# A change to a kernel

A Trainium2 kernel in Tile. Each change is traced through the code before it is run; then its result is given, and at the end why.

## The inputs

From the reference program:

~~~python
kernel_name = 'mk_gnn_preln_d1_gnn_r16_5f8bbf'
~~~

The reference program's inputs, by name, type and shape:

~~~text
x: float32 [6250, 256]
src: int32 [100000]
dst: int32 [100000]
L0_gnn_W1_self: float32 [256, 512]
L0_gnn_W1_neigh: float32 [256, 512]
L0_gnn_b1: float32 [512]
L0_gnn_W2_pool: float32 [512, 512]
L0_gnn_b2_pool: float32 [512]
L0_gnn_W2_self: float32 [512, 512]
L0_gnn_W2_neigh: float32 [512, 512]
L0_gnn_b2: float32 [512]
L0_gnn_W3_neigh: float32 [512, 512]
L0_gnn_b3: float32 [512]
L0_gnn_W4_self: float32 [512, 512]
L0_gnn_W4_neigh: float32 [512, 512]
L0_gnn_b4: float32 [512]
L0_gnn_W_fc: float32 [512, 256]
L0_gnn_b_fc: float32 [256]
~~~

## The kernel

This version passes the check below. Parts that the changes do not touch are left out, as marked.

~~~python
import math
from contextlib import ExitStack, nullcontext
import concourse.bass as bass
import concourse.tile as tile
from concourse import mybir
from concourse.masks import make_identity
from concourse._compat import with_exitstack
F32 = mybir.dt.float32
BF16 = mybir.dt.bfloat16
F16 = mybir.dt.float16
F8 = mybir.dt.float8e4
F32R = mybir.dt.float32r
# ... lines 13 to 16 left out
PSUM = bass.MemoryType.PSUM
DRAM = bass.MemoryType.DRAM
P = 128
EPS = 1e-5
PAD = 8191
G = 4
# ... lines 23 to 29 stand in the diff
EARLY_AT = 310
def _edges_below(n, E, N):
# ... lines 32 to 64 left out
):
    nc = tc.nc
    N, FI = x.shape
    E = src.shape[0]
    FH = W1_self.shape[1]
    FO = W_fc.shape[1]
    NT = (N + P - 1) // P
    NFULL = N // P
    NREM = N - NFULL * P
    NP = NT * P
    T = (E + P - 1) // P
    EP = T * P
    KI = FI // P
    KH = FH // P
    LG = 7
# ... lines 80 to 90 left out
    JC = g_of[HUB[0]][0] * G // P
# ... lines 92 to 96 left out
    for d in range(NT):
        m, s = _edges_below(d * P, E, N)
        m1, s1 = _edges_below((d + 1) * P, E, N)
        lo, hi = max(0.0, m - s) if d else 0.0, m1 + s1
        bl = [b for b in range(NB) if offs[b + 1] > lo and (offs[b] < hi or b == 0)]
        if d == NT - 1 and NB - 1 not in bl:
# ... lines 103 to 114 stand in the diff
    nrow = 0
    for w0, w1_ in ((0, NW1), (NW1, NW)):
        for k in range(k_of[w0]):
            n = sum(1 for w in range(w0, w1_) if k_of[w] > k)
            spans.append((nrow, w0, n, k))
            for i in range(n):
                row_of[w0 + i, k] = nrow + i
            nrow += n
        nrow += -nrow % P
    RB = nrow // P
# ... lines 125 to 131 stand in the diff
    tab_a = dram.tile([H4, P, NT, P // 2], BF16, name="tab_a")
    xq = dram.tile([NP, FO], F32, name="xq")
    assert all(tb % 2 == 0 for tb in BLOCKS)
# ... lines 135 to 143 left out
    stash_k = dram.tile([P, 3, RB * P], F32, name="stash_k")
# ... lines 145 to 163 left out
    ident_b = const.tile([P, P], BF16, name="ident_b")
    nc.vector.tensor_copy(ident_b, ident)
    ident_r = const.tile([P, P], F32R, name="ident_r")
# ... lines 167 to 171 left out
    iota_b = const.tile([P, P], BF16, name="iota_bf")
    nc.gpsimd.iota(iota_b, pattern=[[1, P]], base=0, channel_multiplier=0,
                   allow_small_or_imprecise_dtypes=True)
    iota_w = const.tile([P, NT * WIN], F16, name="iota_w")
    nc.gpsimd.iota(iota_w, pattern=[[1, NT * WIN]], base=0, channel_multiplier=0,
                   allow_small_or_imprecise_dtypes=True)
    pidx = const.tile([P, 1], F32, name="pidxf")
    nc.gpsimd.iota(pidx, pattern=[[0, 1]], base=0, channel_multiplier=1,
                   allow_small_or_imprecise_dtypes=True)
    one = const.tile([P, 1], F32, name="onef")
    nc.vector.memset(one, 1.0)
    root = const.tile([P, 1], F32, name="root")
    nc.scalar.activation(root, one, AF.Sqrt)
# ... lines 185 to 191 stand in the diff
    npair = sum(g1 - g0 + 1 for g0, g1 in g_of)
    M = const.tile([P, npair], F32, name="M")
    m_at = []
    at = 0
# ... lines 196 to 205 left out
    def bank(pool, tag, name, shape=None, bufs=None):
        t = pool.tile([P, FH], F32, tag=one_tag.get(id(pool), tag), name=name, **({"bufs": bufs} if bufs else {}))
        if shape is None:
            return t
        n = math.prod(shape)
# ... lines 211 to 217 stand in the diff
            nc.scalar.dma_start(wl, w[m * P : (m + 1) * P, :])
            wT = wp.tile([P, k_n, P], F32, name="wT", bufs=1)
            pt = bank(pst, "pt", "pt_w", (k_n, P))
            for k in range(k_n):
                nc.tensor.transpose(pt[:, k, :], wl[:, k * P : (k + 1) * P], ident)
            for _ in range(lag):
                yield
            nc.scalar.copy(wT, pt)
            pm = bank(psm, "pm", "pm_w", (rhs.shape[2],))
            for k in range(k_n):
                nc.tensor.matmul(pm, wT[:, k, :], rhs[:, k, :],
# ... lines 229 to 235 stand in the diff
        for k in range(KH):
            nc.tensor.matmul(pm, b[:, k : k + 1].to_broadcast([P, P]), rhs[:, k, :],
                             start=(k == 0), stop=(k == KH - 1))
        nc.scalar.copy(put, pm)
# ... lines 240 to 256 left out
    def halves(v, F, put):
        hi, lo = put[:, :F], put[:, F:]
        nc.scalar.copy(hi, v)
        nc.vector.tensor_sub(lo, v, hi.bitcast(F32))
    def merged(*lists):
        keyed = [((i + 1.0) / len(l), n, i, f) for n, l in enumerate(lists)
                 for i, f in enumerate(l)]
        return [f for _, _, _, f in sorted(keyed, key=lambda v: v[:3])]
# ... lines 265 to 285 stand in the diff
                    if k == 0:
                        hold[0] = bank(psb, "pb", "pb", (NT * WIN,))
                    nc.tensor.matmul(hold[0], hots[0], hots[1], start=(k == 0),
                                     stop=(k == k_of[w] - 1))
                    if k == k_of[w] - 1:
                        c = (w % WT) * WIN
                        nc.vector.tensor_reduce(most[:, w : w + 1], hold[0], AX.X, ALU.max)
                        nc.scalar.copy(A[:, :, c : c + WIN],
                                       hold[0].rearrange("p (s c) -> p s c", c=WIN),
                                       saturate=True)
                        if w % WT == WT - 1:
# ... lines 297 to 324 stand in the diff
                    held["pb"] = bank(psb, "pb", "pb", (2 * NT, WIN2))
                pb = held["pb"]
                nc.tensor.matmul(pb[:, i * NT : (i + 1) * NT, :].rearrange("p s c -> p (s c)"),
                                 held["hs", v // 4][:, v % 4, :], held.pop(("hm", v)),
                                 start=True, stop=True)
                def copy(pb=pb):
                    c = (v - 1) * WIN2
                    nc.scalar.copy(
                        A[:, :, c : c + 2 * WIN2].rearrange("p s (i c) -> p i s c", c=WIN2),
                        pb.rearrange("p (i s) c -> p i s c", s=NT), saturate=True)
                    if v == WT2 - 1:
# ... lines 336 to 342 stand in the diff
                if i == 1:
                    for f in copies[:2]:
# ... lines 345 to 351 left out
    LOOK = 4
    class Hub:
        def __init__(self, work=(), look=LOOK):
# ... lines 355 to 369 left out
        def rest(self):
            at = set(self.hot_at[: self.hot])
            return [(None if i in at else w[0], w[1])
                    for i, w in enumerate(self.work) if i >= self.done]
        def advance(self, to):
            while self.done < min(to, len(self.work)):
# ... lines 376 to 380 left out
                self.work[self.done][1]()
                self.done += 1
    ended = []
# ... lines 384 to 392 stand in the diff
        hot = {}
        pair = []
# ... lines 395 to 406 stand in the diff
        for j in range(j0, j0 + ahead):
            one_hot(j)
        for g in range(g_of[h][0], NG):
            pg = bank(psg, "pg", "pg", (2 * F if wide else F + counts,))
            n = min(G, T - g * G)
            for k in range(n):
                j = g * G + k
                X = ring[:, j % deep, :]
                gather(j)
                if j + ahead < T:
# ... lines 417 to 423 stand in the diff
                        start=(k == 0 and part == 2), stop=(k == n - 1 and part == 1),
                    )
                if counts and j == T - 1:
                    ended.append(mm)
                del hot[j]
                at = j - j0 + 1
                if at > wait:
                    hub.advance(before + math.ceil((len(hub.work) - before) * (at - wait)
                                                   / (T - j0 - wait - rest)))
# ... lines 433 to 442 left out
            for d in range(h, NT):
# ... lines 444 to 447 left out
                for half in (pg[:, :F], pg[:, F:]) if wide else (pg,):
                    if d not in acc:
                        acc[d] = pool.tile([P, F + counts], F32, name="acc", bufs=3)
# ... lines 451 to 456 left out
        while aside:
            for _ in aside.pop(0):
                pass
        for t in [t for t, _ in pair] + list(todo):
# ... lines 461 to 467 stand in the diff
                hold[0] = bank(psd, "pd", "pd", (2 * F if wide else F + extra,))
            a = block(s)
# ... lines 470 to 476 stand in the diff
                if s == own:
                    nc.tensor.matmul(hold[0], ident_r if s in halved else ident_b,
                                     z[:, part * F : (part + 1) * F], start=first, stop=False)
                nc.tensor.matmul(hold[0][:, : F + c], a, z[:, part * F : (part + 1) * F + c],
                                 start=(first and s != own),
                                 stop=(s == ss[-1] and part == order[-1]))
            if s == ss[-1]:
                done(hold[0])
        return [lambda s=s: run(s) for s in ss]
    G2 = 2
    upto2 = ctx.enter_context(ExitStack())
    ahead = upto2.enter_context(tc.tile_pool(name="ahead", bufs=1, side="right"))
    xpool = upto2.enter_context(tc.tile_pool(name="xrows", bufs=3, side="right"))
# ... lines 490 to 503 left out
    def segments():
        dstI, dstF, eqf = scratch(T, I32), scratch(T), scratch(T)
        flen, fhalf = (ahead.tile([P, 1], F32, name=n) for n in ("flenf", "fhalf"))
        flenI = ahead.tile([P, 1], I32, name="flenI")
        for b, tb in enumerate(BLOCKS):
            t0 = offs[b] // P
            for flat, put in ((sflat, srcI), (dflat, dstI)):
                tc.keep_in_program_order(nc.sync.dma_start(
                    put[:, t0 : t0 + tb],
                    flat[offs[b] : offs[b + 1]].rearrange("(p t) -> p t", t=tb),
                ))
        for _ in range(60):
            yield 1
        nc.vector.tensor_copy(dstF, dstI)
        nc.vector.tensor_tensor(same[:, 1:], dstF[:, 1:], dstF[:, : T - 1], op=ALU.is_equal)
        yield 1
        for b, tb in enumerate(BLOCKS):
            t0 = offs[b] // P
            sl_ = slice(t0, t0 + tb)
            nc.vector.memset(same[:, t0 : t0 + 1], 0.0)
            nc.vector.tensor_copy(rows_df[:, b : b + 1], dstF[:, t0 : t0 + 1])
            nc.vector.tensor_copy(rows_dl[:, b : b + 1], dstF[:, t0 + tb - 1 : t0 + tb])
            nc.vector.tensor_scalar(eqf[:, sl_], dstF[:, sl_], rows_df[:, b : b + 1], None,
                                    op0=ALU.is_equal)
            nc.vector.tensor_reduce(flen, eqf[:, sl_], AX.X, ALU.add)
            nc.vector.tensor_scalar(flen, flen, -1.0, None, op0=ALU.add)
            kept_row(b, flen, flenI, fhalf)
            nc.vector.tensor_scalar(flen, flen, float(P), float(run_at[b]), op0=ALU.mult,
                                    op1=ALU.add)
            nc.vector.tensor_add(fixI[:, b : b + 1], flen, pidx)
# ... lines 534 to 544 stand in the diff
    Wb = w1pool.tile([P, KI, FH], F32, name="Wb")
# ... lines 546 to 554 stand in the diff
    part0 = 8
    made = Hub(build(0, As[0], (sk1, mk1, 0), bpool, psb1, part0))
    with ExitStack() as pro:
        pst = pro.enter_context(tc.tile_pool(name="pst0", bufs=3, space=PSUM))
        psm = pro.enter_context(tc.tile_pool(name="psm0", bufs=3, space=PSUM))
        ep = pro.enter_context(tc.tile_pool(name="turn", bufs=1))
        lp = pro.enter_context(tc.tile_pool(name="fln", bufs=2))
        xts = []
        groups = [(i0, min(3, NT - i0)) for i0 in range(0, NT, 3)]
        def load_x(g):
            i0, n = groups[g]
            xt = lp.tile([P, 3, FI], F32, name="xt", bufs=5)[:, :n, :]
# ... lines 567 to 583 left out
        rS = ep.tile([P, JR - JC, P], I32, name="rS")
        nc.scalar.dma_start(rS, sflat[JC * P * P : EX].rearrange("(c p e) -> p c e", p=P, e=P))
# ... lines 586 to 592 stand in the diff
            for c in range(LG):
                nc.vector.bn_stats(sts[c], xts[g][:, c, :])
                if c == 0:
# ... lines 596 to 602 stand in the diff
            nc.scalar.activation(sd, sd, AF.Sqrt)
            norms[g] = mv, sd
# ... lines 605 to 609 left out
        def scaled(g):
            i0, LG = groups[g]
            xt = xts[g]
            mv, rs = norms.pop(g)
            nb = lp.tile([P, 3], F32, name="nb", bufs=3)[:, :LG]
            nc.vector.scalar_tensor_tensor(nb, mv[:, :, 0], -1.0, rs, op0=ALU.mult, op1=ALU.mult)
# ... lines 616 to 635 stand in the diff
        nc.vector.memset(later, float(T))
        for r, w0, n, k in spans:
            nc.gpsimd.iota(win_of[:, r : r + n], pattern=[[1, n]], base=w0,
                           channel_multiplier=0, allow_small_or_imprecise_dtypes=True)
# ... lines 640 to 646 left out
        def select(c):
            nc.vector.tensor_scalar(sel[c], win_of[:, sel_at[c] : sel_at[c] + sel[c].shape[1]],
                                    float(-c * P), pidx, op0=ALU.add, op1=ALU.is_equal)
        ones_b = ep.tile([P, 1], BF16, name="ones_b")
# ... lines 651 to 657 stand in the diff
                           channel_multiplier=wn, allow_small_or_imprecise_dtypes=True)
        cF = ep.tile([P, NC], F32, name="cF")
        cI = ep.tile([P, NC], I32, name="cI")
# ... lines 661 to 671 left out
        within = ep.tile([P, NC], F32, name="within")
# ... lines 673 to 729 left out
        skR = ep.tile([P, RB * P - RB1], F32, name="skf")
        mkR = ep.tile([P, RB * P - RB1], F32, name="mkf")
# ... lines 732 to 821 left out
        def tail_checks(pool):
            wrong = pool.tile([P, JR, P], BF16, name="wrongf", bufs=1)
            for c in range(JR):
                nc.vector.tensor_tensor(wrong[:, c, :], rD[:, c, :], rN[:, c, :], op=ALU.is_gt)
                yield 1
            nc.vector.tensor_reduce(bad[:, 0:1], wrong, AX.XY, ALU.max)
            yield 1
            far = wrong[:, : JR - JC, :]
            for c in range(JR - JC):
                nc.vector.tensor_tensor(
                    far[:, c, :].rearrange("p (g k) -> p g k", k=G),
                    d3[:, c, :].rearrange("p (g k) -> p g k", k=G),
                    dB[:, c * P // G : (c + 1) * P // G, None].to_broadcast([P, P // G, G]),
                    op=ALU.subtract,
                )
                yield 1
            nc.vector.tensor_scalar(dT, dT, float(NP), None, op0=ALU.is_lt)
            yield 1
            lo = g_of[H1][0] * G - JC * P
            for c in range(JR - JC):
                nc.vector.scalar_tensor_tensor(far[:, c, :], far[:, c, :], float(P), d3[:, c, :],
                                               op0=ALU.is_ge, op1=ALU.mult)
                yield 1
            nc.vector.tensor_reduce(bad[:, 2:3], far.rearrange("p c e -> p (c e)")[:, lo:],
                                    AX.X, ALU.max)
            yield 1
        w2p = ep.tile([P, KH, FH], F32, name="w2pf")
        b1c = ep.tile([P, KH], F32, name="b1c")
        b2p = ep.tile([P, FH], F32, name="b2pf")
        def later_loads():
            for t, v in ((w2p, W2_pool.rearrange("(k p) f -> p k f", p=P)),
                         (b1c, b1.rearrange("(k p) -> p k", p=P)),
                         (b2p, b2_pool.rearrange("(o f) -> o f", o=1).to_broadcast([P, FH]))):
                tc.keep_in_program_order(nc.scalar.dma_start(t, v))
# ... lines 856 to 863 stand in the diff
        W1 = RB1 // P
        def rows_of_dst(g):
# ... lines 866 to 904 left out
                check_room()
            elif g == 14:
# ... lines 907 to 914 stand in the diff
            stats(0)
            select(0)
            inverse(0)
            stats(1, lambda: scaled(0))
            for d in range(H1, NT):
# ... lines 920 to 922 left out
                for k in range(4):
                    tc.keep_in_program_order(nc.gpsimd.memset(lim[:, k, d : d + 1], float(ends[k])))
            chunks_at()
            for g in range(len(groups)):
# ... lines 927 to 944 stand in the diff
    with ExitStack() as on:
        pst = on.enter_context(tc.tile_pool(name="pst1", bufs=1, space=PSUM))
        psm = on.enter_context(tc.tile_pool(name="psm1", bufs=1, space=PSUM))
        psg = on.enter_context(tc.tile_pool(name="psg1", bufs=2, space=PSUM))
# ... lines 949 to 965 stand in the diff
                yield 1
                yield 1
                ph = bank(psm, "pm", "pm_o")
                for k in range(KI):
# ... lines 970 to 977 stand in the diff
            r = rmean[:, d : d + 1]
            nc.vector.tensor_copy(deg[:, d : d + 1], acc[:, FI : FI + 1])
            nc.vector.tensor_scalar_max(r, acc[:, FI : FI + 1], 1.0)
# ... lines 981 to 985 left out
            nc.scalar.activation(m1, acc[:, :FI], AF.Copy, scale=r)
            yield 1
            yield 1
# ... lines 989 to 1000 stand in the diff
            nc.scalar.copy(th[:, h0:, :], pt[:, h0:, :])
            nc.sync.dma_start(tab_t[d][:, h0 * P :].rearrange("p (k n) -> p k n", n=P),
                              th[:, h0:, :])
# ... lines 1004 to 1007 left out
            ph = bank(psm, "pm", "pm_hp")
# ... lines 1009 to 1014 left out
            with behind(ended):
                for k in range(KI):
# ... lines 1017 to 1037 stand in the diff
            return pool.tile([P, w], dt, name="nr%d" % next(names), bufs=1)
        names = iter(range(99))
# ... lines 1040 to 1043 left out
        nc.gpsimd.iota(diff, pattern=[[1, P]], base=0, channel_multiplier=-1,
                       allow_small_or_imprecise_dtypes=True)
# ... lines 1046 to 1125 left out
    span3 = upto3.enter_context(tc.tile_pool(name="span3", bufs=1))
# ... lines 1127 to 1139 left out
    KEPT = EARLY[0]
# ... lines 1141 to 1143 left out
    with tc.tile_pool(name="fl2c", bufs=1) as ck, ExitStack() as late:
        pst = psm = late.enter_context(tc.tile_pool(name="pst2", bufs=3, space=PSUM))
        one_tag[id(pst)] = "pw"
        psd = late.enter_context(tc.tile_pool(name="psd2", bufs=2, space=PSUM))
        psb = late.enter_context(tc.tile_pool(name="psb2", bufs=2, space=PSUM))
        psr = late.enter_context(tc.tile_pool(name="psr2", bufs=1, space=PSUM))
        usA = ck.tile([P, KI, FH], F32, name="usA")
        usB = ck.tile([P, KI, FH], F32, name="usB")
        un = ck.tile([P, KH, FH], F32, name="unf")
        skR = ck.tile([P, RB * P - RB1], F32, name="skR")
        mkR = ck.tile([P, RB * P - RB1], F32, name="mkR")
# ... lines 1155 to 1158 left out
        xmore = late.enter_context(tc.tile_pool(name="xrows2", bufs=3))
        def chains():
            for b in range(NB):
                rows = bank(pst, "pt", "rowsf", (2, P))
# ... lines 1163 to 1175 left out
        def products2(wp):
            wfc = weights[:, 14 * FH : 16 * FH].rearrange("p (k f) -> p k f", k=KH)
            nc.scalar.dma_start(wfc, W_fc.rearrange("(k p) f -> p k f", p=P))
            b1c, b2c, b3c, b4c = (load_col(wp, b, f"col{i}")
                                  for i, b in enumerate((b1, b2, b3, b4)))
            bfc = load_row(wp, b_fc, FO, "bfcf")
            B4, V, us = (weights[:, i * KH * FH : (i + 1) * KH * FH].rearrange("p (k f) -> p k f", k=KH)
# ... lines 1183 to 1197 stand in the diff
            yield from bias_rows(psm, b3c, B4, qrow, b2r)
            nc.vector.tensor_add(qrow[:, :FO], qrow[:, :FO], b4r)
        wk = late.enter_context(tc.tile_pool(name="fl2", bufs=2))
# ... lines 1201 to 1256 left out
        def total(d, b):
# ... lines 1258 to 1426 left out
        def widened(got):
            if 1 not in got:
                got[1] = early_pool[0].tile([P, BATCH, P], F32R, name="aw", bufs=4)
                nc.scalar.copy(got[1], got[0])
# ... lines 1431 to 1454 left out
        todo = []
# ... lines 1456 to 1461 left out
        copies = []
        first = [w for d in range(H1, H4)
                 for w in build_narrow(d, (skR, mkR, RB1), npool, psb, copies)]
        hub = Hub(first, 12)
# ... lines 1466 to 1474 left out
        at = 0
        for b in reversed(range(NB)):
# ... lines 1477 to 1479 left out
            for s0 in range(0, tb, G2):
                X = (xmore if at // G2 % 2 else xpool).tile([P, G2, FH], F32, name="X2")
                for k in range(G2):
# ... lines 1483 to 1509 left out
                    if at == MADE_AT:
# ... lines 1511 to 1515 left out
                        split_pool.append(
                            top.enter_context(tc.tile_pool(name="split3", bufs=1)))
# ... lines 1518 to 1575 left out
        wide = {}
        most_wide = max([s1 - s0 for _, s0, s1 in chunks if widen(s0)])
        def widened(i):
            if i < len(chunks) and widen(chunks[i][1]):
                n = chunks[i][2] - chunks[i][1]
                wide[i] = wide_pool.tile([P, most_wide, P], F32R, name="af", bufs=ahead + 2)
                nc.scalar.copy(wide[i][:, :n, :], got[i][:, :n, :])
# ... lines 1583 to 1602 left out
    with ExitStack() as on:
        psd = on.enter_context(tc.tile_pool(name="psd3", bufs=2, space=PSUM))
        psg = on.enter_context(tc.tile_pool(name="psg3", bufs=3, space=PSUM))
        psm = on.enter_context(tc.tile_pool(name="psm3", bufs=2, space=PSUM))
        one_tag[id(psm)] = "pm"
        zk = on.enter_context(tc.tile_pool(name="fz4", bufs=1, side="right"))
# ... lines 1609 to 1612 left out
        for s0, s1 in z4_kept:
            zt = zk.tile([P, s1 - s0, 2 * FO], F32R, name=f"zt{s0}", bufs=1)
            Z4.update({s: zt[:, s - s0, :] for s in range(s0, s1)})
        with tc.tile_pool(name="fl3", bufs=2) as wk:
# ... lines 1617 to 1665 left out
            sums(wk, psg, tab_r, FH, srcE, keyE, jb, H3, done3, 11, Hub(work), wait=14, todo=todo,
# ... lines 1667 to 1669 left out
        with tc.tile_pool(name="fl4", bufs=2) as wk:
# ... lines 1671 to 1711 left out
            sums(wk, psg, tab_s, FO, srcE, keyE, jb, H4, done4, 14, hub, wait=4, todo=todo,
# ... lines 1713 to 1738 left out
    N, FI = x.shape
    E = src.shape[0]
    FH = W1_self.shape[1]
    FO = W_fc.shape[1]
    NT = (N + P - 1) // P
# ... lines 1744 to 1750 left out
    KI = FI // P
    KH = FH // P
    LG = 7
    assert NT % LG == 0 and FO == FI and 2 * FO == FH and 0 < ELAST <= T
    KEY_BITS = PAD_DST.bit_length()
    const = ctx.enter_context(tc.tile_pool(name="const", bufs=1))
    dram = ctx.enter_context(tc.tile_pool(name="dram", bufs=1, space=DRAM))
    pst = ctx.enter_context(tc.tile_pool(name="pst", bufs=2, space=PSUM))
    psm = ctx.enter_context(tc.tile_pool(name="psm", bufs=4, space=PSUM))
# ... lines 1760 to 1777 left out
    nc.gpsimd.iota(diff, pattern=[[1, P]], base=0, channel_multiplier=-1,
                   allow_small_or_imprecise_dtypes=True)
    before = const.tile([P, P], F32, name="before")
    nc.vector.tensor_scalar(before, diff, 0.0, None, op0=ALU.is_gt)
    pidx = const.tile([P, 1], F32, name="pidx")
    nc.gpsimd.iota(pidx, pattern=[[0, 1]], base=0, channel_multiplier=1,
                   allow_small_or_imprecise_dtypes=True)
# ... lines 1785 to 1816 left out
        pw = psh.tile([P, 1], F32, tag="ph", name="pw")
        nc.tensor.matmul(pw, ones, nwrong, start=True, stop=True)
        passF = ep.tile([P, 1], F32, name="passF")
        nc.vector.tensor_scalar(passF, pw, 1.0, float(KEY_BITS), op0=ALU.min, op1=ALU.mult)
# ... lines 1821 to 1836 left out
                pp = psh.tile([P, 2], F32, tag="ph", name="pp")
# ... lines 1838 to 1881 left out
        part = ep.tile([P, T], I32, name="part")
# ... lines 1883 to 1894 left out
        rows = pst.tile([P, 2, P], F32, tag="pt", name="rows")
# ... lines 1896 to 1933 left out
    w2p = load_w(wbig, W2_pool, KH, FH, "w2p")
    us = wbig.tile([P, KH, FH], F32, name="us")
# ... lines 1936 to 1938 left out
    hpool = gather1.enter_context(tc.tile_pool(name="hp", bufs=2))
    with tc.tile_pool(name="ln", bufs=3) as lp:
        for g in range(NT // LG):
            xt = lp.tile([P, LG, FI], F32, name="xt")
# ... lines 1943 to 1976 left out
    def aggregate(xp, table, run, F, G, op, beside=None):
# ... lines 1978 to 1980 left out
            X = xp.tile([P, G, F], F32, name="X")
# ... lines 1982 to 2008 left out
            pc = psm.tile([P, F], F32, tag="pm", name="pc")
# ... lines 2010 to 2012 left out
                pt = pst.tile([P, F], F32, tag="pt", name="ptc")
# ... lines 2014 to 2035 left out
    def total(pool, run, i, F, bufs=6):
# ... lines 2037 to 2046 left out
        pt = pst.tile([P, k, P], F32, tag="pt", name="pt_" + name)
# ... lines 2048 to 2058 left out
                    pt = pst.tile([P, 4, P], F32, tag="pt", name="pt_h0")
# ... lines 2060 to 2063 left out
                    pm = psm.tile([P, 4, P], F32, tag="pm", name="pm_self")
# ... lines 2065 to 2080 left out
            def product(w, rhs, put):
                for m in range(KH):
                    wl = wp.tile([P, FH], F32, name="wl", bufs=3)
                    nc.scalar.dma_start(wl, w[m * P : (m + 1) * P, :])
                    wT = wp.tile([P, KH, P], F32, name="wT", bufs=2)
                    pt = pst.tile([P, KH, P], F32, tag="pt", name="pt_w")
                    for k in range(KH):
                        nc.tensor.transpose(pt[:, k, :], wl[:, k * P : (k + 1) * P], ident)
                    nc.scalar.copy(wT, pt)
                    f = rhs.shape[2]
                    pm = psm.tile([P, f], F32, tag="pm", name="pm_w")
                    for k in range(KH):
                        nc.tensor.matmul(pm, wT[:, k, :], rhs[:, k, :],
                                         start=(k == 0), stop=(k == KH - 1))
                    nc.scalar.copy(put[:, m, :], pm)
# ... lines 2096 to 2101 left out
            pq = psm.tile([P, FH], F32, tag="pm", name="pq")
            bias_rows(pq, b3c, B4)
            nc.scalar.copy(qrow, pq)
            pb = psm.tile([P, FO], F32, tag="pm", name="pb")
# ... lines 2106 to 2111 left out
            pv = psm.tile([P, FH], F32, tag="pm", name="pv")
# ... lines 2113 to 2116 left out
    HB = 8
    hist = psh.tile([P, NT], F32, tag="ph", name="hist")
# ... lines 2119 to 2133 left out
    iota_b = const.tile([P, P], BF16, name="iota_b")
    nc.gpsimd.iota(iota_b, pattern=[[1, P]], base=0, channel_multiplier=0,
                   allow_small_or_imprecise_dtypes=True)
# ... lines 2137 to 2144 left out
            ps = psh.tile([P, NT], F32, tag="ph", name="ps")
# ... lines 2146 to 2187 left out
            pm = psm.tile([P, KH, P], F32, tag="pm", name="pm_h1")
# ... lines 2189 to 2194 left out
            ph = psm.tile([P, FH], F32, tag="pm", name="pm_hp")
# ... lines 2196 to 2198 left out
            hp = wk.tile([P, FH], F32, name="hp", bufs=3)
# ... lines 2200 to 2203 left out
        pm = psm.tile([P, FH], F32, tag="pm", name="pm_ps")
# ... lines 2205 to 2214 left out
            pm = psm.tile([P, FH], F32, tag="pm", name="pm_pr")
# ... lines 2216 to 2264 left out
    shape = inputs["x"].shape
# ... lines 2266 to 2270 left out
~~~

## The check

Each version is built for the chip and then run in the instruction-level simulator with its race detector on. The run must end, and the outputs must be finite and agree with the reference within bounds. A version can fail by a data race, a semaphore race, a deadlock, NaN or inf, wrong values, a read of memory that it has not written, or a refusal by the build. The simulator fills memory that was never written with NaN and refuses most reads of bytes that still belong to an earlier tile. Tile gives a tile its slot at its first write; tiles of one tag take their slots in the order in which the code first writes them, while other ready work may be reordered; a deadlock over slots is found when the kernel is built.

## Change 1, to the kernel above

~~~diff
--- before.py
+++ after.py
@@ -23,7 +23,9 @@
 BLOCKS = (52, 100, 220, 180, 130, 100)
 Z_SIGMA = 5.0
 WIN, WIN2 = 8, 4
-HUB = (8, 20, 22)
+HUB = (12, 20, 22)
+WIDE_BUILT = 8
+UP = float(2 ** 20)
 EARLY = (8, 40)
 MADE_AT = 64
 FIRST_AT = 112
@@ -103,12 +105,13 @@
             bl.append(NB - 1)
         b_of.append((bl[0], bl[-1]))
     H1, H3, H4 = HUB
+    HB = WIDE_BUILT
     WT, WT2 = P // WIN, P // WIN2
-    NW1 = WT * H1
-    NW = NW1 + WT2 * (H4 - H1)
+    NW1 = WT * HB
+    NW = NW1 + WT2 * (H4 - HB)
     NC = 5
-    assert H1 <= H3 <= H4 and NW1 == P and NW + 1 <= NC * P
-    first_of = [w * WIN if w < NW1 else H1 * P + (w - NW1) * WIN2 for w in range(NW + 1)]
+    assert HB <= H1 <= H3 <= H4 and NW1 == P and NW + 1 <= NC * P
+    first_of = [w * WIN if w < NW1 else HB * P + (w - NW1) * WIN2 for w in range(NW + 1)]
     k_of = [math.ceil(_edges_between(lo, hi, E, N) / P) for lo, hi in zip(first_of, first_of[1:])]
     assert all(p >= q for p, q in zip(k_of[:NW1], k_of[1:NW1])) and set(k_of[NW1:]) == {1}
     row_of, spans = {}, []
@@ -125,7 +128,7 @@
     assert EX >= E + k_of[0] * P + P
     const = ctx.enter_context(tc.tile_pool(name="fconst", bufs=1))
     dram = ctx.enter_context(tc.tile_pool(name="fdram", bufs=1, space=DRAM))
-    tab_h = dram.tile([NP, 3 * FI + 4], BF16, name="tab_h")
+    tab_h = dram.tile([NP, FI + FI // 2 + 2], F32, name="tab_h")
     tab_t = dram.tile([NT, P, FH], F32, name="tab_t")
     tab_r = dram.tile([NP, 3 * FH], BF16, name="tab_r")
     tab_s = dram.tile([NP, 2 * FO], F32, name="tab_s")
@@ -185,7 +188,7 @@
     first_p = const.tile([P, P], F32, name="first_p")
     nc.vector.tensor_scalar(first_p, pidx.to_broadcast([P, P]), 0.0, None, op0=ALU.is_equal)
     LOOKS = ((0, 13), (13, 25), (25, 37), (37, NT))
-    most = const.tile([P, NW1 + len(LOOKS) * (H4 - H1)], F32, name="most")
+    most = const.tile([P, NW1 + len(LOOKS) * (H4 - HB)], F32, name="most")
     less = const.tile([P, 1], F32, name="less")
     nc.vector.memset(less, -15.0)
     lim = const.tile([1, 4, NT], F32, name="lim")
@@ -211,7 +214,7 @@
         if len(shape) == 1:
             return t[:, :n]
         return t[:, :n].rearrange("p (a b) -> p a b", b=shape[1])
-    def product(wp, pst, psm, w, rhs, put, lag=0):
+    def product(wp, pst, psm, w, rhs, put, lag=0, scale=None):
         k_n = w.shape[1] // P
         for m in range(w.shape[0] // P):
             wl = wp.tile([P, k_n * P], F32, name="wl", bufs=2)
@@ -229,7 +232,10 @@
                                  start=(k == 0), stop=(k == k_n - 1))
             for _ in range(lag):
                 yield
-            nc.scalar.copy(put[:, m, :], pm)
+            if scale is None:
+                nc.scalar.copy(put[:, m, :], pm)
+            else:
+                nc.scalar.activation(put[:, m, :], pm, AF.Copy, scale=scale)
             yield
     def bias_rows(psm, b, rhs, put, *more):
         pm = bank(psm, "pm", "pm_b", (rhs.shape[2],))
@@ -265,21 +271,35 @@
     def build(d, A, keys, pool, psb, shared=None):
         sk, mk, r0 = keys
         work = []
+        total = sum(k_of[d * WT : (d + 1) * WT])
+        four = {}
         for w in range(d * WT, (d + 1) * WT):
             hold = {}
             for k in range(k_of[w]):
                 r = row_of[w, k] - r0
                 hots = {}
                 def hot(r=r, hots=hots, i=len(work)):
-                    hots[0] = pool.tile([P, P], BF16, name="hs", bufs=LOOK + 3)
-                    if shared is not None and i >= shared and i % 2:
+                    if shared is None:
+                        if i % 4 == 0:
+                            four["ht"] = pool.tile([P, 4, P], BF16, name="ht4", bufs=2)
+                            four["hs"] = pool.tile([P, 4, P], BF16, name="hs4", bufs=3)
+                        nc.scalar.activation(four["ht"][:, i % 4, :], iota_b, AF.Abs,
+                                             bias=sk[:, r : r + 1])
+                        hots[0] = four["hs"][:, i % 4, :]
+                        if i % 4 == 3 or i == total - 1:
+                            n = i % 4 + 1
+                            nc.scalar.activation(four["hs"][:, :n, :], four["ht"][:, :n, :],
+                                                 AF.Relu, bias=one, scale=-1.0)
+                    elif i >= shared and i % 2:
+                        hots[0] = pool.tile([P, P], BF16, name="hs", bufs=LOOK + 3)
                         nc.vector.tensor_scalar(hots[0], iota_b, sk[:, r : r + 1], 0.0,
                                                 op0=ALU.add, op1=ALU.is_equal)
                     else:
+                        hots[0] = pool.tile([P, P], BF16, name="hs", bufs=LOOK + 3)
                         t = pool.tile([P, P], BF16, name="ht", bufs=3)
                         nc.scalar.activation(t, iota_b, AF.Abs, bias=sk[:, r : r + 1])
                         nc.scalar.activation(hots[0], t, AF.Relu, bias=one, scale=-1.0)
-                    hots[1] = pool.tile([P, NT * WIN], BF16, name="hm", bufs=LOOK + 3)
+                    hots[1] = bpool.tile([P, NT * WIN], BF16, name="hm", bufs=LOOK + 3)
                     nc.vector.tensor_scalar(hots[1], iota_w, mk[:, r : r + 1], None,
                                             op0=ALU.is_equal)
                 def run(k=k, w=w, hots=hots, hold=hold):
@@ -297,28 +317,31 @@
                             nc.sync.dma_start(tab_a[d], A.bitcast(BF16))
                 work.append((hot, run))
         return work
-    def build_narrow(d, keys, pool, psb, copies):
+    def build_narrow(d, keys, pool, psb, copies, A_of=None):
         sk, mk, r0 = keys
         work = []
         held = {}
         for v in range(WT2):
-            r = row_of[NW1 + (d - H1) * WT2 + v, 0] - r0
+            r = row_of[NW1 + (d - HB) * WT2 + v, 0] - r0
             def hot(r=r, v=v):
                 i = v % 4
                 if i == 0:
-                    held["ht"] = pool.tile([P, 4, P], BF16, name="ht", bufs=2)
+                    held["ht"] = pool.tile([P, 4, P], BF16, name="ht4", bufs=2)
                 nc.scalar.activation(held["ht"][:, i, :], iota_b, AF.Abs, bias=sk[:, r : r + 1])
-                hm = pool.tile([P, NT * WIN2], BF16, name="hm", bufs=16)
+                if A_of is None:
+                    hm = pool.tile([P, NT * WIN2], BF16, name="hm", bufs=16)
+                else:
+                    hm = bpool.tile([P, NT * WIN], BF16, name="hm", bufs=LOOK + 3)[:, : NT * WIN2]
                 nc.vector.tensor_scalar(hm, iota_w[:, : NT * WIN2], mk[:, r : r + 1], None,
                                         op0=ALU.is_equal)
                 held["hm", v] = hm
                 if i == 3:
-                    hs = pool.tile([P, 4, P], BF16, name="hs", bufs=5)
+                    hs = pool.tile([P, 4, P], BF16, name="hs4", bufs=5 if A_of is None else 3)
                     nc.scalar.activation(hs, held["ht"], AF.Relu, bias=one, scale=-1.0)
                     held["hs", v // 4] = hs
             def run(v=v):
                 if v == 0:
-                    held["A"] = pool.tile([P, NT, P], F8, name="A", bufs=2)
+                    held["A"] = pool.tile([P, NT, P], F8, name="A", bufs=2) if A_of is None else A_of
                 A = held["A"]
                 i = v % 2
                 if i == 0:
@@ -336,7 +359,7 @@
                         nc.scalar.dma_start(tab_a[d], A.bitcast(BF16))
                 def look(n):
                     s0, s1 = LOOKS[n]
-                    at = NW1 + len(LOOKS) * (d - H1) + n
+                    at = NW1 + len(LOOKS) * (d - HB) + n
                     many = pool.tile([P, 13, P], F8, name="many", bufs=1)
                     nc.scalar.activation(many[:, : s1 - s0, :], A[:, s0:s1, :], AF.Relu,
                                          bias=less, accum_out=most[:, at : at + 1], saturate=False)
@@ -384,9 +407,10 @@
     def behind(ins):
         return tc.issue_after(ins[0].ins) if ins else nullcontext()
     def sums(pool, psg, table, F, srcT, keyT, jb, h, done, deep, hub, wait=0, counts=0, todo=None, rest=0,
-             wide=False, aside=()):
+             wide=False, aside=(), paired=False):
         W = 3 * F + (counts and counts + 1)
-        ring = (pool.tile([P, deep, 2 * F], F32R, name="ring", bufs=1) if wide else
+        exact = wide or paired
+        ring = (pool.tile([P, deep, table.shape[1]], F32R, name="ring", bufs=1) if exact else
                 pool.tile([P, deep, W], BF16, name="ring", bufs=1))
         acc = {}
         ahead = 6
@@ -395,12 +419,12 @@
         before = hub.done
         j0 = g_of[h][0] * G
         def one_hot(j):
-            hot[j] = pool.tile([P, P], F32R if wide else BF16, name="hot", bufs=ahead + 4)
+            hot[j] = pool.tile([P, P], F32R if exact else BF16, name="hot", bufs=ahead + (3 if paired else 4))
             nc.vector.tensor_scalar(hot[j], iota_b, keyT[:, j - jb : j - jb + 1], None,
                                     op0=ALU.is_equal)
         def gather(j):
             nc.gpsimd.indirect_dma_start(
-                out=ring[:, j % deep, :].bitcast(F32) if wide else ring[:, j % deep, :],
+                out=ring[:, j % deep, :].bitcast(F32) if exact else ring[:, j % deep, :],
                 out_offset=None, in_=table,
                 in_offset=bass.IndirectOffsetOnAxis(ap=srcT[:, j - jb : j - jb + 1], axis=0),
             )
@@ -417,7 +441,13 @@
                     one_hot(j + ahead)
                 if wide:
                     nc.tensor.matmul(pg, hot[j], X, start=(k == 0), stop=(k == n - 1))
-                for part in () if wide else (2, 0, 1):
+                if paired:
+                    nc.tensor.matmul(pg[:, : F + counts], hot[j].bitcast(BF16)[:, 1::2],
+                                     X.bitcast(F16)[:, 2 * F : 3 * F + counts],
+                                     start=(k == 0), stop=False)
+                    mm = nc.tensor.matmul(pg[:, :F], hot[j], X[:, :F], start=False,
+                                          stop=(k == n - 1))
+                for part in () if exact else (2, 0, 1):
                     c = counts if part == 2 else 0
                     mm = nc.tensor.matmul(
                         pg[:, : F + c], hot[j], X[:, part * F : (part + 1) * F + c],
@@ -461,7 +491,7 @@
             for _ in t:
                 pass
         del todo[:]
-    def dense(ss, block, rows, F, psd, done, extra=0, wide=False, own=None, halved=()):
+    def dense(ss, block, rows, F, psd, done, extra=0, wide=False, own=None, halved=(), paired=False):
         hold = {}
         def run(s):
             if s == ss[0]:
@@ -470,7 +500,11 @@
             z = rows(s)
             if wide:
                 nc.tensor.matmul(hold[0], a, z, start=(s == ss[0]), stop=(s == ss[-1]))
-            order = () if wide else (1, 0) if s in halved else (2, 0, 1)
+            if paired:
+                nc.tensor.matmul(hold[0][:, : F + extra], a[1], z[1][:, : F + extra],
+                                 start=(s == ss[0]), stop=False)
+                nc.tensor.matmul(hold[0][:, :F], a[0], z[0], start=False, stop=(s == ss[-1]))
+            order = () if wide or paired else (1, 0) if s in halved else (2, 0, 1)
             for part in order:
                 c = extra if part == 2 else 0
                 first = s == ss[0] and part == order[0]
@@ -534,11 +568,12 @@
             yield 1
     layer1 = ctx.enter_context(ExitStack())
     zpool = layer1.enter_context(tc.tile_pool(name="zpool", bufs=1))
-    Z1 = zpool.tile([P, NT, 3 * FI + 4], BF16, name="Z1")
-    nc.gpsimd.memset(Z1[:, :, 3 * FI :], 1.0)
-    nc.gpsimd.iota(Z1[:, :, 3 * FI + 1], pattern=[[1, NT]], base=0, channel_multiplier=0,
+    Z1h = zpool.tile([P, NT, FI], F32R, name="Z1h")
+    Z1l = zpool.tile([P, NT, FI + 4], F16, name="Z1l")
+    nc.gpsimd.memset(Z1l[:, :, FI:], 1.0)
+    nc.gpsimd.iota(Z1l[:, :, FI + 1], pattern=[[1, NT]], base=0, channel_multiplier=0,
                    allow_small_or_imprecise_dtypes=True)
-    nc.gpsimd.iota(Z1[:, :, 3 * FI + 2], pattern=[[0, NT]], base=0, channel_multiplier=1,
+    nc.gpsimd.iota(Z1l[:, :, FI + 2], pattern=[[0, NT]], base=0, channel_multiplier=1,
                    allow_small_or_imprecise_dtypes=True)
     w1pool = layer1.enter_context(tc.tile_pool(name="w1", bufs=1))
     Wa = w1pool.tile([P, KI, FH], F32, name="Wa")
@@ -546,9 +581,13 @@
     crow = w1pool.tile([P, FH], F32, name="crow")
     srcT = w1pool.tile([P, (JR - JC) * P], I32, name="srcT")
     keyT = w1pool.tile([P, (JR - JC) * P], F32, name="keyT")
-    RB1 = -(-(max(row_of[w, k] for w in range(WT * H1) for k in range(k_of[w])) + 1) // P) * P
+    RB1 = -(-(max(row_of[w, k] for w in range(NW1) for k in range(k_of[w])) + 1) // P) * P
     sk1 = w1pool.tile([P, RB1], F32, name="sk1")
     mk1 = w1pool.tile([P, RB1], F32, name="mk1")
+    NR1 = WT2 * (H1 - HB)
+    assert all(row_of[NW1 + i, 0] == RB1 + i for i in range(NR1))
+    skR1 = w1pool.tile([P, NR1], F32, name="skf1")
+    mkR1 = w1pool.tile([P, NR1], F32, name="mkf1")
     bpool = layer1.enter_context(tc.tile_pool(name="build1", bufs=1))
     psb1 = layer1.enter_context(tc.tile_pool(name="psb1", bufs=2, space=PSUM))
     As = [bpool.tile([P, NT, P], F8, name="A0", bufs=1)]
@@ -586,7 +625,7 @@
         for g in range(3, 5):
             load_x(g)
         norms = {}
-        def stats(g, within=lambda: None, late=lambda: None):
+        def stats(g, within=lambda: None):
             i0, LG = groups[g]
             mv = lp.tile([P, 3, 2], F32, name="mv", bufs=3)[:, :LG, :]
             sts = [lp.tile([P, 6], F32, name="st", bufs=4) for _ in range(LG)]
@@ -596,7 +635,6 @@
                     within()
                 else:
                     nc.vector.bn_aggr(mv[:, c - 1, :], sts[c - 1])
-            late()
             nc.vector.bn_aggr(mv[:, LG - 1, :], sts[LG - 1])
             sd = lp.tile([P, 3], F32, name="sd", bufs=3)[:, :LG]
             nc.vector.tensor_scalar(sd, mv[:, :, 1], EPS, None, op0=ALU.add)
@@ -616,20 +654,15 @@
             for c in range(LG):
                 nc.scalar.activation(xt[:, c, :], xt[:, c, :], AF.Relu,
                                      bias=nb[:, c : c + 1], scale=rs[:, c : c + 1])
-            nc.scalar.copy(Z1[:, i0 : i0 + LG, :FI], xt)
-        def middle(g):
+            nc.scalar.activation(Z1h[:, i0 : i0 + LG, :], xt, AF.Copy, scale=UP)
+        def lower(g):
             i0, LG = groups[g]
-            nc.vector.tensor_sub(xts[g], xts[g], Z1[:, i0 : i0 + LG, :FI])
-            tc.keep_in_program_order(
-                nc.gpsimd.tensor_copy(Z1[:, i0 : i0 + LG, FI : 2 * FI], xts[g]))
-        def lowest(g):
-            i0, LG = groups[g]
-            nc.vector.tensor_sub(Z1[:, i0 : i0 + LG, 2 * FI : 3 * FI], xts[g],
-                                 Z1[:, i0 : i0 + LG, FI : 2 * FI])
-            nc.sync.dma_start(
-                tab_h[i0 * P : (i0 + LG) * P, :].rearrange("(c p) f -> p c f", p=P),
-                Z1[:, i0 : i0 + LG, :],
-            )
+            rows = tab_h[i0 * P : (i0 + LG) * P, :]
+            hi, lo = Z1h[:, i0 : i0 + LG, :], Z1l[:, i0 : i0 + LG, :]
+            nc.vector.scalar_tensor_tensor(lo[:, :, :FI], xts[g], UP, hi.bitcast(F32),
+                                           op0=ALU.mult, op1=ALU.subtract)
+            nc.sync.dma_start(rows[:, :FI].rearrange("(c p) f -> p c f", p=P), hi.bitcast(F32))
+            nc.sync.dma_start(rows[:, FI:].rearrange("(c p) f -> p c f", p=P), lo.bitcast(F32))
         win_of = ep.tile([P, RB * P], F16, name="win_of")
         nc.vector.memset(win_of, -1.0)
         later = ep.tile([1, RB * P], F16, name="later")
@@ -651,7 +684,7 @@
         nc.vector.memset(ones_b, 1.0)
         iota_n = ep.tile([P, NC * P], F16, name="iota_n")
         SN = ep.tile([P, NC, 2], F32, name="SN")
-        for c0, c1, wn, n0 in ((0, 1, WIN, 0), (1, NC, WIN2, H1 * P)):
+        for c0, c1, wn, n0 in ((0, 1, WIN, 0), (1, NC, WIN2, HB * P)):
             nc.gpsimd.iota(iota_n[:, c0 * P : c1 * P], pattern=[[wn, (c1 - c0) * P]], base=n0,
                            channel_multiplier=0, allow_small_or_imprecise_dtypes=True)
             nc.gpsimd.iota(SN[:, c0:c1, 1], pattern=[[wn * P, c1 - c0]], base=n0,
@@ -856,8 +889,8 @@
             tc.keep_in_program_order(nc.sync.dma_start(
                 rN, dflat[1 : EX + 1].rearrange("(c p e) -> p c e", p=P, e=P)))
         def products1():
-            yield from product(ep, pst, psm, W1_self, w2p, Wa, 1)
-            yield from product(ep, pst, psm, W1_neigh, w2p, Wb, 1)
+            yield from product(ep, pst, psm, W1_self, w2p, Wa, 1, 1.0 / UP)
+            yield from product(ep, pst, psm, W1_neigh, w2p, Wb, 1, 1.0 / UP)
             yield from bias_rows(psm, b1c, w2p, crow, b2p)
         steps = products1()
         pas = {}
@@ -907,8 +940,9 @@
                 tile_ofs()
             elif g == 15:
                 window_keys(skR, mkR, WIN2)
-                nc.sync.dma_start(stash_k[:, 0, RB1:], skR)
-                nc.sync.dma_start(stash_k[:, 1, RB1:], mkR)
+                for i, (v, v1) in enumerate(((skR, skR1), (mkR, mkR1))):
+                    nc.sync.dma_start(stash_k[:, i, RB1:], v)
+                    nc.gpsimd.tensor_copy(v1, v[:, :NR1])
             if g >= 13:
                 made.advance(made.done + 2)
         with tc.manual_schedule(engines={mybir.EngineType.DVE}):
@@ -927,18 +961,15 @@
                 if g + 1 < len(groups):
                     inverse(g + 1)
                 if g + 2 < len(groups):
-                    stats(g + 2, lambda: scaled(g + 1), lambda: lowest(g - 1) if g else None)
-                else:
-                    if g + 1 < len(groups):
-                        scaled(g + 1)
-                    lowest(g - 1)
+                    stats(g + 2, lambda: scaled(g + 1))
+                elif g + 1 < len(groups):
+                    scaled(g + 1)
                 if g + 5 - 1 < len(groups) and g:
                     load_x(g + 5 - 1)
-                middle(g)
+                lower(g)
                 if g >= 3:
                     next(steps, None)
                 rows_of_dst(g)
-            lowest(len(groups) - 1)
             for _ in steps:
                 pass
             tail_keys()
@@ -949,17 +980,18 @@
         psd = on.enter_context(tc.tile_pool(name="psd1", bufs=2, space=PSUM))
         wk = on.enter_context(tc.tile_pool(name="fl1", bufs=2))
         def h0_row(s):
-            return Z1[:, s, :]
+            return Z1h[:, s, :], Z1l[:, s, :]
+        def turn_h0(pt, d):
+            for k in range(KI):
+                c = slice(k * P, (k + 1) * P)
+                nc.tensor.matmul(pt[:, k, :], Z1h[:, d, c], ident_r, start=True, stop=False)
+                nc.tensor.matmul(pt[:, k, :], Z1l[:, d, c], ident_b, start=False, stop=True)
         AHEAD = NT - 12
-        own1 = {}
+        tab_o = dram.tile([NT - AHEAD, P, FH], F32, name="tab_o")
         def own_ahead():
             for d in range(AHEAD, NT):
                 pt = bank(pst, "pt", "pt_o", (2 * KI, P))
-                for k in range(KI):
-                    for part in range(3):
-                        c = part * FI + k * P
-                        nc.tensor.matmul(pt[:, k, :], Z1[:, d, c : c + P], ident_b,
-                                         start=(part == 0), stop=(part == 2))
+                turn_h0(pt, d)
                 t = wk.tile([P, KI, P], F32, name="tho", bufs=1)
                 nc.scalar.copy(t, pt[:, :KI, :])
                 nc.sync.dma_start(tab_t[d][:, : KI * P].rearrange("p (k n) -> p k n", n=P), t)
@@ -970,8 +1002,9 @@
                     nc.tensor.matmul(ph, t[:, k, :], Wa[:, k, :], start=(k == 0),
                                      stop=(k == KI - 1))
                     yield 1
-                own1[d] = wk.tile([P, FH], F32, name=f"own{d}", bufs=1)
-                nc.vector.tensor_add(own1[d], ph, crow)
+                own = wk.tile([P, FH], F32, name="own", bufs=1)
+                nc.vector.tensor_add(own, ph, crow)
+                nc.sync.dma_start(tab_o[d - AHEAD], own)
                 yield 1
                 yield 1
         def done1(d, acc):
@@ -989,12 +1022,11 @@
             yield 1
             pt = bank(pst, "pt", "pt_m", (2 * KI, P))
             h0 = KI if d >= AHEAD else 0
+            if h0:
+                own = wk.tile([P, FH], F32, name="own_l", bufs=2)
+                nc.sync.dma_start(own, tab_o[d - AHEAD])
             if not h0:
-                for k in range(KI):
-                    for part in range(3):
-                        c = part * FI + k * P
-                        nc.tensor.matmul(pt[:, k, :], Z1[:, d, c : c + P], ident_b,
-                                         start=(part == 0), stop=(part == 2))
+                turn_h0(pt, d)
             for k in range(KI):
                 nc.tensor.transpose(pt[:, KI + k, :], m1[:, k * P : (k + 1) * P], ident)
             th = wk.tile([P, 2 * KI, P], F32, name="th")
@@ -1017,21 +1049,44 @@
                     nc.tensor.matmul(ph, th[:, KI + k, :], Wb[:, k, :], start=bool(h0 and k == 0),
                                      stop=(k == KI - 1))
             hp = wk.tile([P, FH], F32, name="hpf")
-            nc.vector.tensor_add(hp, ph, own1[d] if h0 else crow)
+            nc.vector.tensor_add(hp, ph, own if h0 else crow)
             nc.scalar.activation(hp, hp, AF.Relu)
             nc.sync.dma_start(tab_p[d * P : (d + 1) * P, :], hp)
         todo = []
         As.append(wk.tile([P, NT, P], F8, name="A1", bufs=1))
-        builds = [None] + [build(d, As[d % 2], (sk1, mk1, 0), bpool, psb1) for d in range(1, H1)]
-        denses = [dense(range(NT), lambda s, A=As[d % 2]: A[:, s, :], h0_row, FI, psd,
-                        lambda acc, d=d: todo.append(done1(d, acc)), extra=3)
+        copies = []
+        def drain():
+            while copies:
+                copies.pop(0)()
+        builds = [None] + [build(d, As[d % 2], (sk1, mk1, 0), wk, psb1) if d < HB else
+                           build_narrow(d, (skR1, mkR1, RB1), wk, psb1, copies, As[d % 2])
+                           + [drain] for d in range(1, H1)]
+        pieces = [(d, s0) for d in range(H1) for s0 in range(0, NT, LG)]
+        wide = {}
+        def widened(i):
+            if i < len(pieces):
+                d, s0 = pieces[i]
+                wide[i] = wk.tile([P, LG, P], F32R, name="af", bufs=3)
+                nc.scalar.copy(wide[i], As[d % 2][:, s0 : s0 + LG, :])
+        def block1(d, s):
+            i = pieces.index((d, s - s % LG))
+            if i == 0 and s == 0:
+                widened(0)
+            if s % LG == (4 if s >= NT - LG else 0):
+                widened(i + 1)
+            return wide[i][:, s % LG, :], As[d % 2][:, s, :]
+        denses = [dense(range(NT), lambda s, d=d: block1(d, s), h0_row, FI, psd,
+                        lambda acc, d=d: todo.append(done1(d, acc)), extra=3, paired=True)
                   for d in range(H1)]
         work = []
         for d in range(H1):
-            work += merged(denses[d], builds[d + 1]) if d + 1 < H1 else denses[d]
+            if d + 1 < H1:
+                work += merged(denses[d][:-5], builds[d + 1]) + denses[d][-5:]
+            else:
+                work += denses[d]
         hub = Hub(made.rest() + work)
-        sums(wk, psg, tab_h, FI, srcT, keyT, JC * P, H1, done1, 14, hub, counts=3, todo=todo, rest=24,
-             aside=[own_ahead(), tail_checks(wk), segments()])
+        sums(wk, psg, tab_h, FI, srcT, keyT, JC * P, H1, done1, 13, hub, counts=3, todo=todo, rest=24,
+             paired=True, aside=[own_ahead(), tail_checks(wk), segments()])
     layer1.close()
     def node_rows(pool, psm):
         def t(w=NT, dt=F32):
@@ -1183,15 +1238,15 @@
                          for i in range(3))
             b4r = wp.tile([P, FO], F32, name="b4rf")
             b1r, b2r = (weights[:, (3 * KH + i) * FH : (3 * KH + i + 1) * FH] for i in range(2))
-            def prod(w, rhs, put):
-                return product(wp, pst, psm, w, rhs, put)
+            def prod(w, rhs, put, scale=None):
+                return product(wp, pst, psm, w, rhs, put, scale=scale)
             yield from prod(W4_self, wfc, B4[:, :, :FO])
             yield from prod(W4_neigh, wfc, B4[:, :, FO:])
             yield from prod(W3_neigh, B4, V)
             yield from prod(W2_neigh, V, un)
             yield from prod(W2_self, V, us)
-            yield from prod(W1_self, us, usA)
-            yield from prod(W1_neigh, us, usB)
+            yield from prod(W1_self, us, usA, 1.0 / UP)
+            yield from prod(W1_neigh, us, usB, 1.0 / UP)
             yield from bias_rows(psm, b1c, us, b1r)
             yield from bias_rows(psm, b2c, V, b2r, b1r)
             yield from bias_rows(psm, b4c, wfc, b4r, bfc)
~~~

### Trace

1. Hunks in order.
- HUB[0] goes 8 to 12, with WIDE_BUILT = 8 and UP = 2^20.
- Window counts, `first_of` and `most` are based on HB.
- tab_h becomes F32 with 386 columns.
- `product` gains a scale.
- `build` makes one-hots in groups of four (ht4, hs4), and hm always comes from bpool.
- `build_narrow` gains A_of.
- `sums` and `dense` gain `paired`.
- Z1 splits into Z1h (F32R) and Z1l (F16).
- skR1 and mkR1 are added.
- `middle` and `lowest` become `lower`.
- own1 becomes the DRAM tile tab_o.
- `widened` and `block1` (tag af) are added, and ring depth goes 14 to 13.
- usA and usB are scaled by 1/UP.

2. Do the window numbers still agree? WT = 16 and WT2 = 32, so NW1 = 16*8 = 128 and NW = 128 + 32*14 = 576. The old code had H1 = 8, so both are unchanged, and 577 <= 640 holds. RB1 ranges over NW1 as before. `nrow += -nrow % P` rounds up after the first window class, so row_of[NW1+i, 0] = RB1+i, as the new assert wants. NR1 = 32*4 = 128, and skR has at least 448 columns. `most` has 128 + 4*14 columns. d = 8 writes from column 128 and d = 21, n = 3 writes column 183, the last.

3. Row layout. `NT = (N + P - 1) // P` at N = 6250 gives NT = 49, which `NT % LG == 0` and LOOKS of at most 13 tiles allow. One bank bounds FH at 512, so FI = 256 for the arithmetic. A Z1l row is 260 F16, or 130 F32 words; 256 + 130 = 386 equals `FI + FI // 2 + 2`. In `X.bitcast(F16)[:, 2 * F : 3 * F + counts]` the range is 512:771 out of 772. Columns FI..FI+3 are filled by the memset and the two iotas before `lower` sends them. Their values are at most 127, exact in F16. `table.shape[1]` for a wide user such as tab_s is 2*FO, the old width.

4. Arithmetic. hi = round_F32R(x*UP), and lo = x*UP - hi comes from one scalar_tensor_tensor. With x around 8, x*UP is near 2^23. A mantissa of about 11 bits leaves lo near 2^11, well below 65504. The scaling by a power of two is exact. Could the scale leak? h0 and the mean m1 both carry UP, and Wa, Wb, usA and usB all carry 1/UP. crow and b1r are built from w2p and us, which are unscaled. The degree column is unscaled, so `rmean` is right. The factor cancels on both printed paths.

5. Operands. `hot[j].bitcast(BF16)[:, 1::2]` takes the high half of 1.0 (0x3F80), which is 1.0 in BF16, as [P, P] with step 2. F32R meets F32R in every high matmul: hot with X, af with Z1h, Z1h with ident_r. The low matmuls pair BF16 or F8 with F16. The Trainium skill does not name a ban on such mixing. GpSimd touches only SBUF in the copies to skR1. VectorE's F16 output goes to SBUF, so the narrow-write warning of "PSUM — Partial Sum Buffer" does not reach it.

6. PSUM groups. In `paired` the low matmul carries start at k = 0 and covers F+3 = 259 columns; the high one adds to :F with start=False. At k = 1..3 nothing clears. In `turn_h0`, start at k = 1 clears the bits of the shared bank, but the k = 0 group has stopped and its data stays. The transposes of m1 that follow only overwrite their own columns. Each holds.

7. Prologue rotation. At g = 1 `load_x(5)` takes the slot of xts[0] (bufs=5), whose last reader `lower(0)` was issued in trip 0. In trip g, `scaled(g+1)` precedes `lower(g)`; hi for g came from `scaled(g)` one trip earlier. At the last g, 16, `lower(16)` runs after `scaled(16)` in trip 15, so no tail call is needed. `stats` has no caller left with a third argument.

8. Widened blocks. `pieces` has 12*7 entries. Trip d = 0, s = 0: widened(0) and widened(1). s = 7: widened(2), and three slots suffice. s = 42: no call, since 42 % 7 = 0 is not 4. s = 46: widened(7), reading As[1][:, 0:7]. Is A1 complete by then? `merged(denses[d][:-5], builds[d + 1]) + denses[d][-5:]` places s = 44..48 after the whole build, and for narrow builds after `drain`. s = 46 lies in that tail. For d = 11, s = 46, i+1 = 84 is skipped. A rewrite of A0 by builds[2] comes after all of denses[0].

9. Grouped one-hots. In `build`, hs4 is written only at i % 4 == 3 or the last i. Can run(0) come before hot(3)? It needs the Hub to have issued three more hots. The default look is 4, which covers 3 if counted in hots; if counted in work items mixed with dense ones, it would not. The body of Hub is left out, so this stays open. Slots: five outstanding hots fit hm's 7 and touch at most two or three hs4 groups, with bufs=3. The narrow variant uses the same tags, shapes and bufs in wk, and `total` handles a partial last group.

10. Narrow builds in layer 1. `held["A"]` is A_of; `copies` is emptied by `drain`, whose loop also takes anything a copy appends. skR1 is copied at g == 15, before any narrow hot. Layer 2 starts at d = H1 = 12 with offset RB1, rows 128 and up of skR, which come from the stash. tab_a[d] for 8..11 is handled in the `v == WT2 - 1` branch, partly unseen.

11. tab_o. The write at own_ahead is about ten yields per tile, roughly 120 in all. done1(37) is far down the edge stream, hundreds of j after g_of[12]. In the old code own1[d] had to exist at the add; the new load sits earlier in the same generator, a few yields at most. Tile orders the DRAM read behind the write. own_l has two slots and its release needs only the add, which does not depend on a later load.

12. Space per partition in layer 1. Z1: 50176 + 25480 = 75656, equal to 49*1544 before. Ring 21616 to 20072. hot 2560 to 4608. own 24576 to 2048 + 4096. af +10752, ht4 and hs4 +5120, many +1664, keys +1024. The net is about +600 bytes, before srcT and keyT shrink by (JC growth)*1024. Growth is at most about +600 bytes.

13. Weighing. No printed line shows a fault. The riskiest new access is the read of an hs4 slice by `run`, dependent on the Hub look-ahead; `LOOK = 4` against groups of four is the line that closes it if the count is in hots. Next is the early widening of As, closed by the `[-5:]` tail. If the first fails, it would appear as a read of unwritten data. The forecast is a pass, with that reservation.

Verdict before the run: it passes the check (chance of passing: 72 in 100).

### Result

The version passed the check.

## Why change 1 passed

A near version read memory that it had not written, or went out of bounds:

~~~text
RuntimeError: Attempt to read data for sbuf tensor A1_1377 (id: 291) accessed memory that's potentially conflicting with
  - rS_198 (line 623, id: 59)
~~~

From that version to this one:

~~~diff
--- before.py
+++ after.py
@@ -1073,5 +1073,5 @@
             if i == 0 and s == 0:
                 widened(0)
-            if s % LG == (4 if s > NT - LG else 0):
+            if s % LG == (4 if s >= NT - LG else 0):
                 widened(i + 1)
             return wide[i][:, s % LG, :], As[d % 2][:, s, :]
~~~

The printed asserts and `LOOKS`, with `elif g == 15`, give NT = 49 and LG = 7. `widened(7)` copies `As[1][:, 0:7, :]`, all 128 columns. The build fills A1 in strips of 8 columns, and the last strip comes with the last item of `builds[1]`.

`merged(denses[d][:-5], builds[d + 1])` holds s = 0..43. There s = 42 has key 43/44, before that last item's key of 1.0. Only s = 44..48 follow the whole build.

With `s >= NT - LG`, s = 42 needs 42 % 7 == 4, which fails. The call waits for s = 46, inside the tail. The near version's `s > NT - LG` is false at 42, so the test becomes 0 == 0 and the copy is issued at s = 42 (and again at 46). At d = 0 a strip of A1 is still unwritten. A1's slot lies on bytes that belonged to `rS` of the closed prologue, which is the pair that the message names.

The rule comes from the code and the message. A read placed ahead of the write in program order gets no dependency on that write, and the simulator refuses most reads of bytes that still belong to an earlier tile, this copy's among them. For later d the early copy would take a stale or partly rebuilt block; not run.

On a chip. No chip run of this version is shown, and a pass in the simulator leaves that open.

The trace in hindsight. The forecast was right. Step 8 decided it: it ran s = 42, found no call because 42 % 7 = 0 is not 4, and placed s = 46 in the tail of s = 44..48. The near version's failure is the case it excludes.

Step 11 is false in "about ten yields per tile, roughly 120 in all": the printed body of `own_ahead` yields 2 + KI + 2 = 6 times at KI = 2, so 72 for 12 tiles.

Step 9 left the Hub look-ahead open because its body is not printed. The pass settles that doubt for the simulator, as it does the mixed operands of step 5 and the `v == WT2 - 1` branch of step 10.

To carry over. When a change prefetches from a buffer that interleaved work is still filling, evaluate the trigger at the exact boundary index and check that every call falls after the last writer in program order.
